# A change to a kernel

A Trainium2 kernel in raw Bass. Each change is traced through the code before it is run; then its result is given, and at the end why.

## The inputs

From the reference program:

~~~python
kernel_name = 'mk_gnn_resnorm_d1_gnn_r32_2a2f4e'
_drawn_inputs = setup_inputs
def setup_inputs(seed: int=0):
    np.random.seed(seed)
    _w = jnp.asarray
    def _rec_inputs():
        import jax
        import jax.numpy as jnp
        _gk = jax.random.key(seed)
        x = -0.000202 + 1 * jax.random.normal(jax.random.fold_in(_gk, 1), (50000, 64), jnp.float32)
        _s = jax.random.randint(jax.random.fold_in(_gk, 2), (25000,), 0, 50000, jnp.int32)
        _d = jax.random.randint(jax.random.fold_in(_gk, 3), (25000,), 0, 50000, jnp.int32)
        _loop = jnp.arange(50000, dtype=jnp.int32)
        src = jnp.concatenate([_s, _d, _loop])
        dst = jnp.concatenate([_d, _s, _loop])
        _o = jnp.argsort(dst, stable=True)
        src = src[_o]
        dst = dst[_o]
        return (x, src, dst)
    x, src, dst = _rec_inputs()
    def _L0_gnn_setup():
        import jax, jax.numpy as jnp
        import numpy as np
        N_NODES = 3125
        N_EDGES = 50000
        D = 64
        def _ngcf_conv(x, W1, W2, src, dst, n_nodes):
            ones = jnp.ones(src.shape[0], dtype=x.dtype)
            deg_out = jnp.clip(jax.ops.segment_sum(ones, src, num_segments=n_nodes), 1.0)
            deg_in = jnp.clip(jax.ops.segment_sum(ones, dst, num_segments=n_nodes), 1.0)
            norm = jax.lax.rsqrt(deg_out[src] * deg_in[dst])
            h_src = x[src]
            h_dst = x[dst]
            msg = (h_src @ W1 + h_src * h_dst @ W2) * norm[:, None]
            agg = jax.ops.segment_sum(msg, dst, num_segments=n_nodes)
            return x @ W1 + agg
        key = jax.random.key(seed)
        ks = jax.random.split(key, 8)
        s = 1.0 / np.sqrt(D)
        return {'x': jax.random.normal(ks[0], (N_NODES, D), dtype=jnp.float32), 'edge_src': jax.random.randint(ks[1], (N_EDGES,), 0, N_NODES, dtype=jnp.int32), 'edge_dst': jax.random.randint(ks[2], (N_EDGES,), 0, N_NODES, dtype=jnp.int32), 'W1_1': jax.random.normal(ks[3], (D, D), dtype=jnp.float32) * s, 'W2_1': jax.random.normal(ks[4], (D, D), dtype=jnp.float32) * s, 'W1_2': jax.random.normal(ks[5], (D, D), dtype=jnp.float32) * s, 'W2_2': jax.random.normal(ks[6], (D, D), dtype=jnp.float32) * s}
    _L0_gnn_all = _L0_gnn_setup()
    _L0_gnn_in = {k: v for k, v in _L0_gnn_all.items() if k in ('W1_1', 'W2_1', 'W1_2', 'W2_2')}
    del _L0_gnn_all
    return {'x': x, 'src': src, 'dst': dst, 'L0_gnn_W1_1': _L0_gnn_in['W1_1'], 'L0_gnn_W2_1': _L0_gnn_in['W2_1'], 'L0_gnn_W1_2': _L0_gnn_in['W1_2'], 'L0_gnn_W2_2': _L0_gnn_in['W2_2']}
def setup_inputs(seed=0):
    import zlib
    import numpy as np
    out = dict(_drawn_inputs(seed))
    spreads = {}
    factors = {}
    for name, (base, spread) in spreads.items():
        noise = np.random.default_rng([zlib.crc32(name.encode()), seed]).standard_normal(out[name].shape)
        drawn = base * np.exp(spread * noise) if base else spread * noise
        out[name] = jnp.asarray(drawn.astype(out[name].dtype))
    for name, factor in factors.items():
        out[name] = (out[name] * factor).astype(out[name].dtype)
    return out
~~~

## The kernel

This version passes the check below. Parts that the changes do not touch are left out, as marked.

~~~python
from contextlib import ExitStack
import numpy as np
import concourse.bass as bass
from concourse import mybir
P = 128
N_NODES, D, N_EDGES = 50000, 64, 100000
EPS = 1e-5
F32 = mybir.dt.float32
I32 = mybir.dt.int32
F16 = mybir.dt.float16
BF16 = mybir.dt.bfloat16
ALU = mybir.AluOpType
ACT = mybir.ActivationFunctionType
AX = mybir.AxisListType
TILES = 392
FULL_TILES = N_NODES // P
LAST_ROWS = N_NODES - FULL_TILES * P
ROW = D + 1
CAP = 130
REACH = 384
CHUNKS = 398
LOW = 1024
def band(c):
    return range(max(0, (P * c - REACH) // CAP + 1), min(TILES - 1, (P * c + P - 1) // CAP) + 1)
RUN = 8 * P
EB = RUN // P
EP = -(-N_EDGES // RUN)
RAWS = EP * EB
LAST_RUN = N_EDGES - (EP - 1) * RUN
FULL_RUNS = 96
NO_EDGE = 65536
SHIFT = TILES
WIN = 7
BACK = 3
FRAME_PS = [14] * 6 + [8, 4, 2]
FRAME_P0 = [sum(FRAME_PS[:k]) for k in range(len(FRAME_PS) + 1)]
FRAMES = len(FRAME_PS)
FRAME_TILE = [4 * p for p in FRAME_P0]
FRAME_SHIFT = [round((FRAME_TILE[k] + FRAME_TILE[k + 1]) / 2 * (CAP - P) / P) for k in range(FRAMES)]
SPAN = 64
PIECES = [(k, b, 4) for k in range(7) for b in (0, 4)] + [(7, 0, 8), (8, 0, 8)]
LAST_PIECE = [max(i for i, p in enumerate(PIECES) if p[0] == k) for k in range(FRAMES)]
NORM_FRAMES = [1, 3, 5, 6, 7, 8]
NORM_END = [FRAME_TILE[k + 1] - BACK for k in NORM_FRAMES[:-1]] + [TILES]
NORM_TILES = [(a, b) for a, b in zip([0] + NORM_END, NORM_END)]
X_FIRST = 99
X_LOADS = [(a, a + 33) for a in range(0, X_FIRST, 33)] + [(a, min(a + 42, FULL_TILES)) for a in range(X_FIRST, FULL_TILES, 42)]
assert EP == sum(FRAME_PS) and EP == FULL_RUNS + 2 and X_LOADS[-1][1] == FULL_TILES
def top(a):
    return a.bitcast(BF16).rearrange("p (d two) -> p d two", two=2)[:, :, 1]
def prepare(nc, x, src, dst, tables, keepers):
    k = keepers
    with ExitStack() as ctx:
        def sb(name, shape, dt=F32):
            return ctx.enter_context(nc.sbuf_tensor("a_" + name, shape, dt))
        def sem(name):
            return ctx.enter_context(nc.semaphore("a_" + name))
        flat = k.xh[:, :, :].rearrange("p t d -> p (t d)")
        at = [X_FIRST * ROW]
        def scratch(width=RUN, dt=F32):
            a = flat[0:EP, at[0]:at[0] + width]
            at[0] += width
            return a if dt is F32 else a.bitcast(dt)
# ... lines 64 to 81 left out
        root, square = sb("root", [P, TILES]), sb("square", [P, TILES])
        row_f = sb("row_f", [P, CHUNKS])
        zero, nil = sb("zero", [1, ROW]), sb("nil", [P, 4 * SPAN], F16)
        bank = [ctx.enter_context(nc.psum_tensor(f"a_bank{i}", [P, 512], F32)) for i in range(8)]
# ... lines 86 to 91 left out
        hots_made, spread_made, piece_placed, added = sem("hots_made"), sem("spread_made"), sem("piece_placed"), sem("added")
# ... lines 93 to 100 left out
        ARRAYS = [lane, col, stile, slane, low, number_h]
        COPIES = {0: lane_t, 2: value_t[0], 3: value_t[1], 4: value_t[2], 5: value_t[3]}
        FRAME_BANK = [0, 1, 2, 3, 4, 5, 6, 0, 1]
        def by_raw(a, f, b0=0, n=EB):
            return a[:, :].rearrange("q (b p) -> q b p", b=EB)[:, b0:b0 + n, FRAME_P0[f]:FRAME_P0[f + 1]]
        def frame(f):
            return bank[FRAME_BANK[f]][:, 0:4 * SPAN].rearrange("p (a c) -> p a c", a=4)
# ... lines 108 to 114 left out
            def load(i):
                a, b = X_LOADS[i]
                sp.dma_start(k.xh[:, a:b, 0:D], x_full[:, a:b, :]).then_inc(x_in[i], 16)
# ... lines 118 to 143 left out
        def _(pool):
            G = nc.gpsimd
# ... lines 146 to 166 left out
            G.tensor_scalar(number_h, number, float(LOW), 1.0 / 64, ALU.add, ALU.mult).then_inc(number_made, 1)
            G.iota(win_s[:, :, :], pattern=[[1, WIN + max(FRAME_SHIFT)], [0, FRAME_PS[0]]], base=-BACK, channel_multiplier=0, **free).then_inc(consts, 1)
            G.iota(win_n[:, :, :], pattern=[[1, WIN], [0, FRAME_PS[0]]], base=-BACK - SHIFT, channel_multiplier=0, **free).then_inc(consts, 1)
            G.affine_select(out=step16[:, :], in_=step16[:, :], compare_op=ALU.not_equal, fill=64.0,
# ... lines 171 to 181 left out
        def _(pe):
            def array(a):
                for b in range(EB):
                    last = nc.tensor.transpose(half(a)[:, b * EP:(b + 1) * EP], ARRAYS[a][:, b * P:(b + 1) * P], ident16[0:EP, 0:EP])
                last.then_inc(turned, 1)
            pe.wait_ge(base_made, 1)
            pe.wait_ge(built, 3)
            nc.tensor.transpose(bank[6][0:1, 0:EP], base[:, RUN - 1:RUN], k.ident[0:EP, 0:EP]).then_inc(base_up, 1)
            pe.wait_ge(carry_made, 1)
            nc.tensor.matmul(bank[7][0:EP, 0:1], carry_row[0:1, 0:EP], k.ones[0:1, 0:1], start=True, stop=True).then_inc(carry_down, 1)
            pe.wait_ge(consts, 1)
            for a in range(5):
# ... lines 194 to 197 left out
            def clear(f):
                if f in (0, 7):
                    pe.wait_ge(copied, 1)
                elif f in (1, 8):
                    pe.wait_ge(rel_made, 1)
                elif f < 6:
                    pe.wait_ge(copied, f)
                if f >= 7:
                    pe.wait_ge(added, f - 6)
                nc.tensor.matmul(frame(f), nil[:, 0:P], nil[:, :].rearrange("p (a c) -> p a c", a=4), start=True, stop=False, skip_group_check=True)
            def place(i):
                f, b0, nb = PIECES[i]
                if i == 0 or PIECES[i - 1][0] != f:
                    clear(f)
                    pe.wait_ge(spread_made, f + 1)
                pe.wait_ge(hots_made, i + 1)
                n = FRAME_PS[f]
                for b in range(b0, b0 + nb):
# ... lines 216 to 220 left out
            def differ(n):
                a, b = NORM_TILES[n]
                pe.wait_ge(number16_made, n + 1)
                if n == 0:
                    pe.wait_ge(consts, 7)
                nc.tensor.matmul(bank[7][:, a:b], step16[:, :], k.number16[:, a + 1:b + 1], start=True, stop=False, skip_group_check=True)
                nc.tensor.matmul(bank[7][:, a:b], wrap16[:, :], k.number16[:, a:b], start=False, stop=True, skip_group_check=True).then_inc(differed, 1)
            for i in range(len(PIECES)):
                place(i)
# ... lines 230 to 235 left out
        def _(act):
            A = nc.scalar.activation
            rows = src[0:FULL_RUNS * RUN].rearrange("(p j) -> p j", j=RUN)
            act.dma_start(s_i[0:FULL_RUNS, :], rows).then_inc(src_in, 16)
            act.wait_ge(padded, 2)
            act.dma_start(s_i[FULL_RUNS:FULL_RUNS + 1, :], src[FULL_RUNS * RUN:(FULL_RUNS + 1) * RUN].unsqueeze(0)).then_inc(src_in, 16)
            act.dma_start(s_i[EP - 1:EP, 0:LAST_RUN], src[(EP - 1) * RUN:N_EDGES].unsqueeze(0)).then_inc(src_in, 16)
            def copy(a):
                act.wait_ge(turned, a + 1)
                A(COPIES[a][:, :], half(a)[:, 0:RAWS], ACT.Copy).then_inc(copied, 1)
# ... lines 246 to 249 left out
            act.wait_ge(ints_made, 2)
            A(col, col_i, ACT.Copy, scale=1.0 / P).then_inc(halves_made, 1)
            copy(0)
            act.wait_ge(ints_made, 3)
# ... lines 254 to 267 left out
        def _(dve):
            V = nc.vector
            n = [0]
            def step(ins):
                n[0] += 1
                ins.then_inc(made, 1)
                dve.wait_ge(made, n[0])
# ... lines 275 to 277 left out
            V.memset(nil[:, :], 0.0)
            V.memset(k.xh[:, FULL_TILES:TILES, :], 0.0).then_inc(tail_made, 1)
            V.memset(k.eps[:, :], EPS)
            V.memset(k.tally[:, :], 0.0)
# ... lines 282 to 293 left out
            step(V.scalar_tensor_tensor(ahead, tile_i, float(CAP), kb, ALU.mult, ALU.subtract))
            V.tensor_tensor_scan(base, ahead, ahead, 0.0, ALU.max, ALU.max).then_inc(base_made, 1)
            dve.wait_ge(src_in, 48)
            V.tensor_tensor(is_self, s_i, own, ALU.is_equal)
            dve.wait_ge(base_up, 1)
            step(V.tensor_copy(base_row[:, :], bank[6][0:1, 0:EP]))
            V.tensor_tensor_scan(carry_row[:, 1:EP + 1], base_row[:, :], base_row[:, :], 0.0, ALU.max, ALU.max).then_inc(carry_made, 1)
            step(V.tensor_tensor(step_up, after, own, ALU.subtract))
            step(V.scalar_tensor_tensor(drop_i, step_up, 0.0, is_self, ALU.not_equal, ALU.mult))
# ... lines 303 to 311 left out
            V.tensor_single_scalar(low_i, own, LOW - 1, op=ALU.bitwise_and).then_inc(ints_made, 1)
            def hots(i):
                f, b0, nb = PIECES[i]
                if i >= 3:
                    dve.wait_ge(piece_placed, i - 2)
                w = FRAME_PS[f]
                V.tensor_tensor(hot[i % 3][:, :, 0:nb * w].rearrange("q l (b p) -> q l b p", b=nb), lanes[:, :, 0:w].unsqueeze(2).to_broadcast([P, P, nb, w]),
                                by_raw(lane_t, f, b0, nb).unsqueeze(1).to_broadcast([P, P, nb, w]), ALU.is_equal).then_inc(hots_made, 1)
            def spreads(f):
                w = FRAME_PS[f]
# ... lines 322 to 333 left out
            def add(f):
                dve.wait_ge(piece_placed, LAST_PIECE[f] + 1)
                t = FRAME_TILE[f]
                m = 4 * FRAME_PS[f] + WIN - 1
                s = k.grid[:, :, t + FRAME_SHIFT[f]:t + FRAME_SHIFT[f] + m]
                V.tensor_tensor(s, s, frame(f)[:, 0:3, 0:m], ALU.add)
                V.tensor_tensor(node_grid[:, t:t + m], node_grid[:, t:t + m], frame(f)[:, 3, 0:m], ALU.add).then_inc(added, 1)
                dve.wait_ge(added, f + 1)
            def degrees(i):
                a, b = NORM_TILES[i]
                dve.wait_ge(differed, i + 1)
                V.tensor_scalar(k.deg[:, a:b], bank[7][:, a:b], 2.0, 1.0, ALU.add, ALU.max).then_inc(deg_made, 1)
            def norms(i):
                a, b = NORM_TILES[i]
                r, q, d = root[:, a:b], square[:, a:b], k.deg[:, a:b]
                dve.wait_ge(root_made, i + 1)
                step(V.reciprocal(r, r))
                step(V.tensor_tensor(q, r, r, ALU.mult))
                step(V.tensor_tensor(q, q, d, ALU.mult))
                step(V.tensor_scalar(q, q, -0.5, 1.5, ALU.mult, ALU.add))
                V.tensor_tensor(k.xh[:, a:b, D], r, q, ALU.mult).then_inc(norm_made, 1)
            def row_numbers(a, b):
                step(V.scalar_tensor_tensor(row_f[:, a:b], k.grid[:, 1, BACK + a:BACK + b], float(TILES), k.grid[:, 0, BACK + a:BACK + b], ALU.mult, ALU.add))
                step(V.tensor_scalar(row_f[:, a:b], row_f[:, a:b], float(-TILES), 0.0, ALU.add, ALU.max))
                V.tensor_single_scalar(k.row_i[:, a:b], row_f[:, a:b], float(P * TILES), op=ALU.min)
            V.tensor_reduce(k.extreme[0:EP, 1:2], step_up, AX.X, ALU.min).then_inc(checked, 1)
            step(V.scalar_tensor_tensor(is_self, base, carry[:, :], ahead, ALU.max, ALU.subtract))
            V.tensor_reduce(k.extreme[0:EP, 0:1], is_self, AX.X, ALU.max).then_inc(checked, 1)
            dve.wait_ge(copied, 1)
            dve.wait_ge(consts, 5)
# ... lines 364 to 396 left out
            row_numbers(CHUNKS - 40, CHUNKS)
            degrees(5)
            norms(4)
            norms(5)
BATCH = [8] * 49 + [4, 2]
FIRST = [sum(BATCH[:b]) for b in range(len(BATCH) + 1)]
BATCHES = len(BATCH)
GROUP = [(t, t + 8) for t in range(0, TILES - 8, 8)] + [(TILES - 8, TILES - 4), (TILES - 4, TILES)]
GROUPS = len(GROUP)
GN = 8
RING = 4
BANKS = 3
COUNTED = [[b for b in range(BATCHES) if (b % 4 == 3) == l] for l in range(2)]
assert FIRST[-1] == CHUNKS
def batch_of(chunk):
    return max(b for b in range(BATCHES) if FIRST[b] <= chunk)
BEGINS = [CAP * a // P for a, _ in GROUP]
ENDS = [batch_of(min(CHUNKS - 1, (CAP * (b - 1) + REACH - 1) // P)) for _, b in GROUP]
GROUP_OF = [g for g, (a, b) in enumerate(GROUP) for _ in range(a, b)]
def ended(s):
    return [g for g in range(GROUPS) if ENDS[g] == s]
def layer(nc, l, x, out, tables, flag, keepers):
    k = keepers
    with ExitStack() as ctx:
        def sb(name, shape, dt=F32):
            return ctx.enter_context(nc.sbuf_tensor(f"c{l}_" + name, shape, dt))
        def sem(name):
            return ctx.enter_context(nc.semaphore(f"c{l}_" + name))
        def ps(name, shape):
            return ctx.enter_context(nc.psum_tensor(f"c{l}_" + name, shape, F32))
# ... lines 427 to 430 left out
        hot_l, hot_t = sb("hot_l", [P, 8, P], F16), sb("hot_t", [P, 8, TILES], F16)
# ... lines 432 to 441 left out
        p_sum = [ps(f"sum{i}", [P, GN, D]) for i in range(BANKS)]
        p_out = [ps(f"out{i}", [P, GN, D]) for i in range(2)]
        p_turn = [ps(f"turn{i}", [P, 4, P]) for i in range(2)]
        split, sel_made, summed, own_made, scaled_made, sums_made, uv_made, turned, uvt_made, multiplied = (sem(n) for n in (
            "split", "sel_made", "summed", "own_made", "scaled_made", "sums_made", "uv_made", "turned", "uvt_made", "multiplied"))
        rows_scaled, rest_made, y_made, step_made = (sem(n) for n in ("rows_scaled", "rest_made", "y_made", "step_made"))
        z_made, total_made, centred, squared, var_made, std_made, rstd_made = (sem(n) for n in (
            "z_made", "total_made", "centred", "squared", "var_made", "std_made", "rstd_made"))
        hots_made, counted, cleared = sem("hots_made"), sem("counted"), sem("cleared")
        tally_made, tallied = sem("tally_made"), sem("tallied")
        gathered = [sem(f"gathered{j}") for j in range(RING)]
        stored, res_in = [sem(f"stored{j}") for j in range(2)], [sem(f"res_in{j}") for j in range(3)]
        block = ctx.enter_context(nc.Block())
        x_full = x[0:FULL_TILES * P, :].rearrange("(t p) d -> p t d", p=P)
        out_full = out[0:FULL_TILES * P, :].rearrange("(t p) d -> p t d", p=P)
        parts = yr if l == 0 else rows
        part_ring = (2, RING)[l]
        STEPS = range(BATCHES + 5)
        def done(eng, s, v):
            if v > 0:
                eng.wait_ge(s, v)
        def landed(eng, b):
            eng.wait_ge(gathered[b % RING], 16 * sum(BATCH[b % RING:b + 1:RING]))
        def wide(g):
            return GROUP[g][1] - GROUP[g][0]
        @block.sync
        def _(sp):
            if l == 1:
                sp.wait_ge(cleared, 1)
            table1 = tables[1][1:1 + P * TILES, :].rearrange("(p t) d -> p t d", p=P)
            stores = [0, 0]
            def fetch(g):
                a, b = GROUP[g]
                done(sp, z_made, g - 2)
                n = min(b, FULL_TILES) - a
                sp.dma_start(res[:, g % 3, 0:n], x_full[:, a:a + n, :]).then_inc(res_in[g % 3], 16)
                if b > FULL_TILES:
                    sp.dma_start(res[0:LAST_ROWS, g % 3, n], x[FULL_TILES * P:N_NODES, :]).then_inc(res_in[g % 3], 16)
            def store(g):
                a, b = GROUP[g]
                sp.wait_ge(y_made, g + 1)
                stores[g % 2] += 1
                if l == 0:
                    sp.dma_start(table1[:, a:b, :], y[:, g % 2, 0:b - a]).then_inc(stored[g % 2], 16)
                    return
                n = min(b, FULL_TILES) - a
                sp.dma_start(out_full[:, a:a + n, :], y[:, g % 2, 0:n]).then_inc(stored[g % 2], 16)
                if b > FULL_TILES:
                    stores[g % 2] += 1
                    sp.dma_start(out[FULL_TILES * P:N_NODES, :], y[0:LAST_ROWS, g % 2, n]).then_inc(stored[g % 2], 16)
            for s in STEPS:
                if l == 1:
                    for g in ended(s):
                        fetch(g)
                for g in ended(s - 2 - 2 * l):
                    store(g)
            for j in range(2):
                sp.wait_ge(stored[j], 16 * stores[j])
        @block.gpsimd
        def _(pool):
            for b in range(BATCHES):
                done(pool, (rows_scaled, summed)[l], b - RING + 1)
                for i in range(BATCH[b]):
                    c = FIRST[b] + i
                    nc.gpsimd.indirect_dma_start(out=rows[:, b % RING, i], out_offset=None, in_=tables[l],
                                                 in_offset=bass.IndirectOffsetOnAxis(ap=k.row_i[:, c:c + 1], axis=0)).then_inc(gathered[b % RING], 16)
        @block.tensor
        def _(pe):
# ... lines 510 to 513 left out
                    c = FIRST[b] + i
                    for g in range(GROUPS):
                        if BEGINS[g] == c:
                            done(pe, uv_made, g - BANKS + 1)
                    for n, t in enumerate(band(c)):
                        g = GROUP_OF[t]
                        first = c == BEGINS[g] and t == GROUP[g][0]
                        for q, part in enumerate((top(parts[:, b % part_ring, i]), top(rest[:, b % 2, i]), lo[:, b % 2, i])):
                            last = nc.tensor.matmul(p_sum[g % BANKS][:, t - GROUP[g][0], :], sel[:, b % 2, i, n * P:(n + 1) * P], part,
                                                    start=first and q == 0, stop=q == 2, skip_group_check=True)
                last.then_inc(summed, 1)
            def count(b):
                pe.wait_ge(hots_made, COUNTED[l].index(b) + 1)
                for i in range(BATCH[b]):
                    last = nc.tensor.matmul(k.p_count[:, 0:TILES], hot_l[:, i], hot_t[:, i], start=l == 0 and b == COUNTED[0][0] and i == 0,
                                            stop=l == 1 and b == COUNTED[1][-1] and i == BATCH[b] - 1, skip_group_check=True)
                last.then_inc(counted, 1)
            def multiply(g):
                pe.wait_ge(uvt_made, g + 1)
                done(pe, (y_made, z_made)[l], g - 1)
                for n in range(wide(g)):
                    last = nc.tensor.matmul(p_out[g % 2][:, n, :], uvt[:, g % 2, n, :], k.wcat[:, l, :], start=True, stop=True)
                last.then_inc(multiplied, 1)
            def turn(g):
                pe.wait_ge(uv_made, g + 1)
                done(pe, uvt_made, g)
                for n in range(wide(g)):
                    last = nc.tensor.transpose(p_turn[n // 4][:, n % 4, :], uv[:, g % 2, n].rearrange("p a d -> p (a d)"), k.ident[:, :])
                last.then_inc(turned, 1)
            for s in STEPS:
                if s < BATCHES:
                    add_up(s)
                for g in ended(s - 2):
                    multiply(g)
                for g in ended(s - 1):
                    turn(g)
                if s in COUNTED[l]:
                    count(s)
            if l == 1:
                pe.wait_ge(tally_made, 1)
                nc.tensor.matmul(k.p_count[0:1, 400:404], k.ones[:, :], k.tally[:, :], start=True, stop=True).then_inc(tallied, 1)
        @block.scalar
        def _(act):
            A = nc.scalar.activation
            def add_own(g):
                a, b = GROUP[g]
                done(act, sums_made, g - 1)
                for t in range(a, b):
                    last = A(own[:, g % 2, t - a, :], k.xh[:, t, 0:D], ACT.Copy, scale=k.xh[:, t, D:ROW])
                last.then_inc(own_made, 1)
            def scale(g):
                a, b = GROUP[g]
                act.wait_ge(sums_made, g + 1)
                for t in range(a, b):
                    last = A(p_sum[g % BANKS][:, t - a, :], p_sum[g % BANKS][:, t - a, :], ACT.Copy, scale=k.xh[:, t, D:ROW])
                last.then_inc(scaled_made, 1)
            def turned_back(g):
                act.wait_ge(turned, g + 1)
                done(act, multiplied, g - 1)
                w = wide(g)
                for h in range(0, w, 4):
                    last = A(uvt[:, g % 2, h:h + 4, :], p_turn[h // 4][:, :, :], ACT.Copy)
                last.then_inc(uvt_made, 1)
            def relu(g):
                a, b = GROUP[g]
                act.wait_ge(multiplied, g + 1)
                A(k.xh[:, a:b, 0:D], p_out[g % 2][:, 0:b - a, :], ACT.Relu)
                done(act, stored[g % 2], 16 * (g // 2))
                for t in range(a, b):
                    last = A(y[:, g % 2, t - a, :], p_out[g % 2][:, t - a, :], ACT.Relu, scale=k.xh[:, t, D:ROW])
                last.then_inc(y_made, 1)
            def square(g):
                act.wait_ge(centred, g + 1)
                done(act, var_made, g)
                A(sq[:, 0:wide(g)], z[:, g % 4, 0:wide(g)], ACT.Square).then_inc(squared, 1)
            def deviate(g):
                act.wait_ge(var_made, g + 1)
                A(std[:, g % 4], var[:, g % 4], ACT.Sqrt, bias=k.eps[:, :], scale=1.0 / D).then_inc(std_made, 1)
            def normalize(g):
                act.wait_ge(rstd_made, g + 1)
                done(act, stored[g % 2], 16 * (g // 2))
                for n in range(wide(g)):
                    last = A(y[:, g % 2, n, :], z[:, g % 4, n, :], ACT.Copy, scale=rstd[:, g % 4, n:n + 1])
                last.then_inc(y_made, 1)
            for s in STEPS:
                if l == 1:
                    for g in ended(s - 4):
                        deviate(g)
                for g in ended(s - 1):
                    scale(g)
                for g in ended(s):
                    add_own(g)
                if l == 1:
                    for g in ended(s - 4):
                        normalize(g)
                    for g in ended(s - 3):
                        square(g)
                else:
                    for g in ended(s - 2):
                        relu(g)
                for g in ended(s - 1):
                    turned_back(g)
        @block.vector
        def _(dve):
            V = nc.vector
            n_steps = [0]
            def step(ins):
                n_steps[0] += 1
                ins.then_inc(step_made, 1)
                dve.wait_ge(step_made, n_steps[0])
            def select(b):
                done(dve, summed, b - 1)
                for i in range(BATCH[b]):
                    c = FIRST[b] + i
                    t, w = band(c)[0], P * len(band(c))
                    a = P * t % LOW
                    last = V.tensor_scalar(sel[:, b % 2, i, 0:w], k.place[:, a:a + w], k.grid[:, 2, BACK + c:BACK + c + 1], None, ALU.is_equal)
                last.then_inc(sel_made, 1)
            def cut(b):
                n, j = BATCH[b], b % 2
                landed(dve, b)
                done(dve, summed, b - 1)
                whole = parts[:, b % part_ring, 0:n]
                if l == 0:
                    V.tensor_tensor(whole, rows[:, b % RING, 0:n, 0:D], rows[:, b % RING, 0:n, D:ROW].to_broadcast([P, n, D]), ALU.mult).then_inc(rows_scaled, 1)
                    dve.wait_ge(rows_scaled, b + 1)
                high = whole.rearrange("p c d -> p (c d)")
                V.tensor_tensor(rest[:, j, 0:n].rearrange("p c d -> p (c d)"), high, top(high), ALU.subtract).then_inc(rest_made, 1)
                dve.wait_ge(rest_made, b + 1)
                low = rest[:, j, 0:n].rearrange("p c d -> p (c d)")
                V.tensor_tensor(lo[:, j, 0:n].rearrange("p c d -> p (c d)"), low, top(low), ALU.subtract).then_inc(split, 1)
            def hots(b):
                i = COUNTED[l].index(b)
                n, c = BATCH[b], FIRST[b]
                done(dve, counted, i)
                for m in range(n):
                    slot = slice(BACK + c + m, BACK + c + m + 1)
                    V.tensor_scalar(hot_l[:, m], k.place[:, 0:P], k.grid[:, 1, slot], None, ALU.is_equal)
                    last = V.tensor_scalar(hot_t[:, m], k.place[:, 0:TILES], k.grid[:, 0, slot], None, ALU.is_equal)
                last.then_inc(hots_made, 1)
            def join(g):
                w, bank = wide(g), p_sum[g % BANKS]
                dve.wait_ge(own_made, g + 1)
                dve.wait_ge(summed, ENDS[g] + 1)
                V.tensor_tensor(bank[:, 0:w], bank[:, 0:w], own[:, g % 2, 0:w], ALU.add).then_inc(sums_made, 1)
            def products(g):
                a, b = GROUP[g]
                w, j, bank = b - a, g % 2, p_sum[g % BANKS]
                h = k.xh[:, a:b, 0:D]
                dve.wait_ge(scaled_made, g + 1)
                done(dve, turned, g - 1)
                V.tensor_tensor(uv[:, j, 0:w, 0, :], bank[:, 0:w], h, ALU.add)
                V.tensor_tensor(uv[:, j, 0:w, 1, :], bank[:, 0:w], h, ALU.mult).then_inc(uv_made, 1)
            def centre(g):
                w, j, r = wide(g), g % 4, g % 3
                dve.wait_ge(multiplied, g + 1)
                dve.wait_ge(res_in[r], 16 * (g // 3 + 1) + 16 * (g == GROUPS - 1))
                done(dve, y_made, g - 3)
                V.tensor_tensor(z[:, j, 0:w], res[:, r, 0:w], p_out[g % 2][:, 0:w], ALU.add).then_inc(z_made, 1)
                dve.wait_ge(z_made, g + 1)
                V.tensor_reduce(total[:, j, 0:w], z[:, j, 0:w], AX.X, ALU.add).then_inc(total_made, 1)
                dve.wait_ge(total_made, g + 1)
                V.scalar_tensor_tensor(z[:, j, 0:w], total[:, j, 0:w].unsqueeze(2).to_broadcast([P, w, D]), -1.0 / D, z[:, j, 0:w],
                                       ALU.mult, ALU.add).then_inc(centred, 1)
            def vary(g):
                w, j = wide(g), g % 4
                dve.wait_ge(squared, g + 1)
                V.tensor_reduce(var[:, j, 0:w], sq[:, 0:w], AX.X, ALU.add).then_inc(var_made, 1)
            def deviate(g):
                dve.wait_ge(std_made, g + 1)
                V.reciprocal(rstd[:, g % 4], std[:, g % 4]).then_inc(rstd_made, 1)
            def check():
                V.tensor_scalar(checks[:, 0:1], k.extreme[:, 0:1], float(REACH - 1), None, ALU.is_gt)
                V.tensor_scalar(checks[:, 1:2], k.extreme[:, 1:2], 0.0, None, ALU.is_lt)
                V.tensor_scalar(filled[:, :], k.grid[:, 2, BACK:BACK + CHUNKS], 1.0, None, ALU.is_ge)
                step(V.tensor_scalar(here[:, :], k.number16[:, 1:TILES + 1], 0.0, None, ALU.is_gt))
                V.tensor_reduce(k.tally[:, 0:1], checks[:, :], AX.X, ALU.add)
                V.tensor_reduce(k.tally[:, 1:2], filled[:, :], AX.X, ALU.add)
                V.tensor_reduce(k.tally[:, 2:3], here[:, :], AX.X, ALU.add)
            def verdict():
                dve.wait_ge(counted, len(COUNTED[1]))
                V.memset(differs[:, FULL_TILES:TILES], 0.0)
                step(V.scalar_tensor_tensor(differs[:, 0:FULL_TILES], k.p_count[:, 0:FULL_TILES], 1.0, k.deg[:, 0:FULL_TILES], ALU.add, ALU.not_equal))
                last = slice(FULL_TILES, FULL_TILES + 1)
                step(V.scalar_tensor_tensor(differs[0:LAST_ROWS, last], k.p_count[0:LAST_ROWS, last], 1.0, k.deg[0:LAST_ROWS, last], ALU.add, ALU.not_equal))
                V.tensor_reduce(k.tally[:, 3:4], differs[:, :], AX.X, ALU.add).then_inc(tally_made, 1)
            def verdict_end():
                dve.wait_ge(tallied, 1)
                step(V.tensor_copy(totals[:, :], k.p_count[0:1, 400:404]))
                for c, want in enumerate((0, N_EDGES - N_NODES, N_NODES, 0)):
                    last = V.tensor_scalar(bad[:, c:c + 1], totals[:, c:c + 1], float(want), None, ALU.not_equal)
                step(last)
                step(V.tensor_reduce(totals[:, 0:1], bad[:, :], AX.X, ALU.add))
                V.tensor_copy(flag[:, :], totals[:, 0:1])
            if l == 0:
                check()
            else:
                V.memset(std[:, :, :], 1.0)
                V.memset(var[:, :, :], 1.0)
                V.memset(res[:, :, :, :], 0.0).then_inc(cleared, 1)
            select(0)
            for s in STEPS:
                if l == 1:
                    for g in ended(s - 4):
                        vary(g)
                for g in ended(s - 1):
                    join(g)
                if s < BATCHES:
                    cut(s)
                if s + 1 < BATCHES:
                    select(s + 1)
                if l == 1:
                    for g in ended(s - 4):
                        deviate(g)
                for g in ended(s - 1):
                    products(g)
                if s in COUNTED[l]:
                    hots(s)
                if l == 1:
                    for g in ended(s - 2):
                        centre(g)
            if l == 1:
                verdict()
                verdict_end()
GP = 125
G_CHUNKS = N_EDGES // GP
G_TILES = N_NODES // GP
G_GROUP = 8
G_GROUPS = G_TILES // G_GROUP
assert G_CHUNKS * GP == N_EDGES and G_GROUPS * G_GROUP * GP == N_NODES
G_DRAM = {"g_table": (N_NODES, D), "g_hidden": (N_NODES, D), "g_sums": (N_NODES + GP, D),
          "g_deg0": (N_NODES + GP, 1), "g_deg1": (N_NODES + GP, 1)}
def general_path(nc, x, src, dst, weights, out, dram, run_if):
    with ExitStack() as ctx:
        def sb(name, shape, dt=F32):
            return ctx.enter_context(nc.sbuf_tensor("g_" + name, shape, dt))
        def sem(name):
            return ctx.enter_context(nc.semaphore("g_" + name))
        ident, before = sb("ident", [GP, GP]), sb("before", [GP, GP])
# ... lines 753 to 764 left out
        mean, var, std, rstd = (sb(n, [GP, G_GROUP]) for n in ("mean", "var", "std", "rstd"))
        res = sb("res", [GP, G_GROUP, D])
        p_row = ctx.enter_context(nc.psum_tensor("g_p_row", [GP, 512], F32))
        p_sum = ctx.enter_context(nc.psum_tensor("g_p_sum", [GP, 512], F32))
        p_turn = [ctx.enter_context(nc.psum_tensor(f"g_p_turn{h}", [P, 512], F32)) for h in range(2)]
        p_out = ctx.enter_context(nc.psum_tensor("g_p_out", [GP, 512], F32))
# ... lines 771 to 775 left out
        multiplied, act_made, centred, squared = sem("multiplied"), sem("act_made"), sem("centred"), sem("squared")
# ... lines 777 to 783 left out
        PASSES = [(src, dram["g_deg0"], False), (dst, dram["g_deg1"], False),
                  (dst, dram["g_sums"], True), (dst, dram["g_sums"], True)]
        @block.sync
        def _(sp):
            with run_if(sp):
# ... lines 789 to 791 left out
                def keys(n):
                    with sp.Fori(0, G_CHUNKS) as c:
                        sp.dma_start(key_i[:, :], PASSES[n][0][bass.ds(c * GP, GP)].unsqueeze(1)).then_inc(key_in, 16)
                        sp.dma_start(from_i[:, :], src[bass.ds(c * GP, GP)].unsqueeze(1)).then_inc(key_in, 16)
                        sp.wait_ge(added, 16 * c + 16 * (1 + n * G_CHUNKS))
                        sp.nop(nofuse=True)
# ... lines 798 to 809 left out
                for l in range(2):
# ... lines 811 to 813 left out
                    with sp.Fori(0, G_GROUPS) as g:
                        sp.dma_start(xg[:, :, :], (xv if l == 0 else hv)[:, part(g), :]).then_inc(group_in, 16)
                        sp.dma_start(res[:, :, :], xv[:, part(g), :]).then_inc(group_in, 16)
                        sp.dma_start(sg[:, :, :], sv[:, part(g), :]).then_inc(group_in, 16)
                        sp.wait_ge(group_made, g + (1 + done))
                        sp.dma_start((tv if l == 0 else ov)[:, part(g), :], yg[:, :, :]).then_inc(group_out, 16)
                        if l == 0:
                            sp.dma_start(hv[:, part(g), :], zg[:, :, :]).then_inc(hidden_out, 16)
                            sp.wait_ge(hidden_out, 16 * g + 16)
                            sp.nop(nofuse=True)
                        sp.wait_ge(group_out, 16 * g + 16 * (1 + done))
                        sp.nop(nofuse=True)
        @block.gpsimd
        def _(pool):
            with run_if(pool):
# ... lines 829 to 837 left out
                def clear_sums():
                    with pool.Fori(0, G_GROUPS) as g:
                        pool.dma_start(sv[:, bass.ds(g * G_GROUP, G_GROUP), :],
                                       zero[:, :].rearrange("p (t d) -> p t d", d=D)).then_inc(cleared, 16)
# ... lines 842 to 848 left out
                for n, (_, into, gather) in enumerate(PASSES):
# ... lines 850 to 854 left out
                    with pool.Fori(0, G_CHUNKS) as c:
                        if gather:
                            pool.wait_ge(key_in, 32 * c + 32 * (1 + done))
                            pool.nop(nofuse=True)
                            pool.wait_ge(group_out, 16 * G_GROUPS * (n - 1))
                            pool.indirect_dma_start(out=rows[:, :], out_offset=None, in_=dram["g_table"],
                                                    in_offset=bass.IndirectOffsetOnAxis(ap=from_i[:, :], axis=0)).then_inc(gathered, 16)
                        pool.wait_ge(total_made, c + (1 + done))
                        pool.nop(nofuse=True)
                        pool.indirect_dma_start(out=into, out_offset=bass.IndirectOffsetOnAxis(ap=to_i[:, :], axis=0),
                                                in_=total[:, 0:D if gather else 1], in_offset=None, compute_op=ALU.add).then_inc(added, 16)
                        pool.wait_ge(added, 16 * c + 16 * (1 + done))
                        pool.nop(nofuse=True)
        @block.tensor
        def _(pe):
            with run_if(pe):
                pe.wait_ge(consts, 6)
                pe.wait_ge(w_in, 64)
                def edges(n):
                    done, gather = n * G_CHUNKS, PASSES[n][2]
                    with pe.Fori(0, G_CHUNKS) as c:
                        pe.wait_ge(key_spread, c + (1 + done))
                        nc.tensor.matmul(p_row[:, 0:GP], key_b[:, :], ident[:, :], start=True, stop=True).then_inc(key_turned, 1)
                        pe.wait_ge(same_made, c + (1 + done))
                        if gather:
                            pe.wait_ge(gathered, 16 * c + 16 * (1 + (n - 2) * G_CHUNKS))
                            nc.tensor.matmul(p_sum[:, 0:D], same[:, :], rows[:, :], start=True, stop=True).then_inc(summed, 1)
                        else:
                            nc.tensor.matmul(p_sum[:, 0:1], same[:, :], ones[:, :], start=True, stop=True).then_inc(summed, 1)
                edges(0)
                edges(1)
                for l in range(2):
                    edges(2 + l)
                    with pe.Fori(0, G_GROUPS) as g:
# ... lines 889 to 894 left out
                        for t in range(G_GROUP):
                            last = nc.tensor.matmul(p_out[:, t * D:(t + 1) * D], uvt[:, t, :], wcat[:, l, :], start=True, stop=True)
                        last.then_inc(multiplied, 1)
        @block.scalar
        def _(act):
            with run_if(act):
                act.wait_ge(deg_made, 1)
                nc.scalar.activation(root[:, :, :], deg[:, :, :], ACT.Sqrt).then_inc(rooted, 1)
                for l in range(2):
                    with act.Fori(0, G_GROUPS) as g:
# ... lines 905 to 908 left out
                        if l == 1:
                            act.wait_ge(centred, g + 1)
                            nc.scalar.activation(sq[:, :, :], zg[:, :, :], ACT.Square).then_inc(squared, 1)
                            act.wait_ge(var_made, g + 1)
                            nc.scalar.activation(std[:, :], var[:, :], ACT.Sqrt, bias=eps[:, :], scale=1.0 / D).then_inc(std_made, 1)
        @block.vector
        def _(dve):
            with run_if(dve):
                V = nc.vector
# ... lines 918 to 923 left out
                def stepper(base, per_round, i):
                    n = [0]
                    def step(ins):
                        n[0] += 1
                        ins.then_inc(made, 1)
                        dve.wait_ge(made, i * per_round + (base + n[0]))
                    return step, n
                def edges(n):
                    done, gather = n * G_CHUNKS, PASSES[n][2]
                    K = 8
                    with dve.Fori(0, G_CHUNKS) as c:
                        step, k = stepper(count[0], K, c)
                        dve.wait_ge(key_in, 32 * c + 32 * (1 + done))
                        step(V.tensor_copy(key[:, :], key_i[:, :]))
                        V.tensor_copy(key_b[:, :], key[:, :].to_broadcast([GP, GP])).then_inc(key_spread, 1)
                        step(V.tensor_tensor(shifted[:, :], key[:, :], spare[:, :], ALU.subtract))
                        dve.wait_ge(key_turned, c + (1 + done))
                        step(V.tensor_scalar(same[:, :], p_row[:, 0:GP], key[:, :], None, ALU.is_equal))
                        V.tensor_copy(total[:, 0:1], ones[:, :]).then_inc(same_made, 1)
# ... lines 943 to 946 left out
                        step(V.tensor_copy(to_i[:, :], to_f[:, :]))
                        dve.wait_ge(summed, c + (1 + done))
                        w = D if gather else 1
                        V.tensor_copy(total[:, 0:w], p_sum[:, 0:w]).then_inc(total_made, 1)
                        assert k[0] == K
                    count[0] += K * G_CHUNKS
                def spread(k, g):
                    return norm[:, k, bass.ds(g * G_GROUP, G_GROUP)].unsqueeze(2).to_broadcast([GP, G_GROUP, D])
# ... lines 955 to 967 left out
                with dve.Fori(0, G_GROUPS) as g:
                    dve.wait_ge(group_in, 16 * g + 16)
                    V.tensor_tensor(yg[:, :, :], xg[:, :, :], spread(0, g), ALU.mult).then_inc(group_made, 1)
                for l in range(2):
                    edges(2 + l)
                    K = 3 if l == 0 else 7
# ... lines 974 to 1000 left out
    def __init__(k, keep, ctx, weights):
        k.weights = weights
        k.ident, k.ones, k.eps = (keep(n, [P, w], F32, ctx) for n, w in (("ident", P), ("ones", 1), ("eps", 1)))
        k.place = keep("place", [P, LOW + 4 * P], F16, ctx)
        k.wcat = keep("wcat", [2 * D, 2, D], F32, ctx)
        k.grid = keep("grid", [P, 3, CHUNKS + 10], F32, ctx)
        k.row_i = keep("row_i", [P, CHUNKS], I32, ctx)
        k.number16 = keep("number16", [P, TILES + 1], F16, ctx)
        k.deg = keep("deg", [P, TILES], F32, ctx)
        k.extreme, k.tally = keep("extreme", [P, 2], F32, ctx), keep("tally", [P, 4], F32, ctx)
        k.xh = keep("xh", [P, TILES, ROW], F32, ctx)
INPUTS = ["x", "src", "dst", "L0_gnn_W1_1", "L0_gnn_W2_1", "L0_gnn_W1_2", "L0_gnn_W2_2"]
def build(nc, x, src, dst, weights, out, dram):
    tables = [dram["table0"], dram["table1"]]
    with ExitStack() as last:
        def keep(name, shape, dt=F32, stack=last):
            return stack.enter_context(nc.sbuf_tensor("k_" + name, shape, dt))
        flag = keep("flag", [1, 1], I32)
        with ExitStack() as ctx:
            k = Kept(keep, ctx, weights)
            prepare(nc, x, src, dst, tables, k)
            k.p_count = ctx.enter_context(nc.psum_tensor("k_p_count", [P, 512], F32))
            for l in range(2):
                layer(nc, l, x, out, tables, flag, k)
        def if_needed(eng):
            return eng.If(eng.value_load(flag[0:1, 0:1]) > 0)
        general_path(nc, x, src, dst, weights, out, dram, if_needed)
def kernel(**inputs):
# ... lines 1029 to 1032 left out
    for name in INPUTS:
        a = np.ascontiguousarray(inputs[name])
        arrays["in_" + name] = a
        aps[name] = nc.dram_tensor("in_" + name, a.shape, mybir.dt.from_np(a.dtype), kind="ExternalInput").ap()
    out = nc.dram_tensor("out", (N_NODES, D), F32, kind="ExternalOutput").ap()
    dram = {n: nc.dram_tensor(n, s, F32, kind="Internal").ap()
# ... lines 1039 to 1043 left out
~~~

## The check

Each version is built for the chip and then run in the instruction-level simulator with its race detector on. The run must end, and the outputs must be finite and agree with the reference within bounds. A version can fail by a data race, a semaphore race, a deadlock, NaN or inf, wrong values, a read of memory that it has not written, or a refusal by the build. The simulator fills memory that was never written with NaN and refuses most reads of bytes that still belong to an earlier tile.

## Change 1, to the kernel above

~~~diff
--- before.py
+++ after.py
@@ -406,7 +406,14 @@
 GN = 8
 RING = 4
 BANKS = 3
-COUNTED = [[b for b in range(BATCHES) if (b % 4 == 3) == l] for l in range(2)]
+COUNTED = [[b for b in range(48) if b % 4 != 3], [b for b in range(48) if b % 4 == 3] + [48, 49, 50]]
+COUNT_AT = [{b: b for b in COUNTED[0] if b < 45}, {b: b for b in COUNTED[1] if b < 45}]
+for l, late in enumerate(([45, 46], [47, 48, 49, 50])):
+    for i, b in enumerate(late):
+        COUNT_AT[l][3 + 8 * i if l == 0 else 5 + 8 * i] = b
+COUNTS = [[COUNT_AT[l][s] for s in sorted(COUNT_AT[l])] for l in range(2)]
+END_GROUPS = (GROUPS - 2, GROUPS - 1)
+assert sorted(COUNTS[0] + COUNTS[1]) == list(range(BATCHES))
 assert FIRST[-1] == CHUNKS
 def batch_of(chunk):
     return max(b for b in range(BATCHES) if FIRST[b] <= chunk)
@@ -456,7 +463,7 @@
         out_full = out[0:FULL_TILES * P, :].rearrange("(t p) d -> p t d", p=P)
         parts = yr if l == 0 else rows
         part_ring = (2, RING)[l]
-        STEPS = range(BATCHES + 5)
+        STEPS = range(BATCHES + 6)
         def done(eng, s, v):
             if v > 0:
                 eng.wait_ge(s, v)
@@ -493,7 +500,7 @@
                 if l == 1:
                     for g in ended(s):
                         fetch(g)
-                for g in ended(s - 2 - 2 * l):
+                for g in ended(s - 2 - 3 * l):
                     store(g)
             for j in range(2):
                 sp.wait_ge(stored[j], 16 * stores[j])
@@ -523,10 +530,10 @@
                                                     start=first and q == 0, stop=q == 2, skip_group_check=True)
                 last.then_inc(summed, 1)
             def count(b):
-                pe.wait_ge(hots_made, COUNTED[l].index(b) + 1)
+                pe.wait_ge(hots_made, COUNTS[l].index(b) + 1)
                 for i in range(BATCH[b]):
-                    last = nc.tensor.matmul(k.p_count[:, 0:TILES], hot_l[:, i], hot_t[:, i], start=l == 0 and b == COUNTED[0][0] and i == 0,
-                                            stop=l == 1 and b == COUNTED[1][-1] and i == BATCH[b] - 1, skip_group_check=True)
+                    last = nc.tensor.matmul(k.p_count[:, 0:TILES], hot_l[:, i], hot_t[:, i], start=l == 0 and b == COUNTS[0][0] and i == 0,
+                                            stop=l == 1 and b == COUNTS[1][-1] and i == BATCH[b] - 1, skip_group_check=True)
                 last.then_inc(counted, 1)
             def multiply(g):
                 pe.wait_ge(uvt_made, g + 1)
@@ -547,8 +554,8 @@
                     multiply(g)
                 for g in ended(s - 1):
                     turn(g)
-                if s in COUNTED[l]:
-                    count(s)
+                if s in COUNT_AT[l]:
+                    count(COUNT_AT[l][s])
             if l == 1:
                 pe.wait_ge(tally_made, 1)
                 nc.tensor.matmul(k.p_count[0:1, 400:404], k.ones[:, :], k.tally[:, :], start=True, stop=True).then_inc(tallied, 1)
@@ -578,6 +585,8 @@
                 a, b = GROUP[g]
                 act.wait_ge(multiplied, g + 1)
                 A(k.xh[:, a:b, 0:D], p_out[g % 2][:, 0:b - a, :], ACT.Relu)
+                if g in END_GROUPS:
+                    return
                 done(act, stored[g % 2], 16 * (g // 2))
                 for t in range(a, b):
                     last = A(y[:, g % 2, t - a, :], p_out[g % 2][:, t - a, :], ACT.Relu, scale=k.xh[:, t, D:ROW])
@@ -598,19 +607,21 @@
             for s in STEPS:
                 if l == 1:
                     for g in ended(s - 4):
+                        square(g)
+                    for g in ended(s - 5):
                         deviate(g)
                 for g in ended(s - 1):
-                    scale(g)
+                    if g not in END_GROUPS:
+                        scale(g)
+                if l == 0:
+                    for g in ended(s - 2):
+                        relu(g)
                 for g in ended(s):
                     add_own(g)
                 if l == 1:
-                    for g in ended(s - 4):
-                        normalize(g)
-                    for g in ended(s - 3):
-                        square(g)
-                else:
-                    for g in ended(s - 2):
-                        relu(g)
+                    for g in ended(s - 5):
+                        if g not in END_GROUPS:
+                            normalize(g)
                 for g in ended(s - 1):
                     turned_back(g)
         @block.vector
@@ -643,7 +654,7 @@
                 low = rest[:, j, 0:n].rearrange("p c d -> p (c d)")
                 V.tensor_tensor(lo[:, j, 0:n].rearrange("p c d -> p (c d)"), low, top(low), ALU.subtract).then_inc(split, 1)
             def hots(b):
-                i = COUNTED[l].index(b)
+                i = COUNTS[l].index(b)
                 n, c = BATCH[b], FIRST[b]
                 done(dve, counted, i)
                 for m in range(n):
@@ -656,6 +667,23 @@
                 dve.wait_ge(own_made, g + 1)
                 dve.wait_ge(summed, ENDS[g] + 1)
                 V.tensor_tensor(bank[:, 0:w], bank[:, 0:w], own[:, g % 2, 0:w], ALU.add).then_inc(sums_made, 1)
+            def norms(g):
+                a, b = GROUP[g]
+                return k.xh[:, a:b, D:ROW].to_broadcast([P, b - a, D])
+            def scale(g):
+                bank = p_sum[g % BANKS][:, 0:wide(g)]
+                dve.wait_ge(sums_made, g + 1)
+                V.tensor_tensor(bank, bank, norms(g), ALU.mult).then_inc(scaled_made, 1)
+            def scaled_rows(g):
+                w = wide(g)
+                dve.wait_ge(multiplied, g + 1)
+                done(dve, stored[g % 2], 16 * (g // 2))
+                V.scalar_tensor_tensor(y[:, g % 2, 0:w], p_out[g % 2][:, 0:w], 0.0, norms(g), ALU.max, ALU.mult).then_inc(y_made, 1)
+            def normalize(g):
+                w, j = wide(g), g % 4
+                dve.wait_ge(rstd_made, g + 1)
+                done(dve, stored[g % 2], 16 * (g // 2))
+                V.tensor_tensor(y[:, g % 2, 0:w], z[:, j, 0:w], rstd[:, j, 0:w].unsqueeze(2).to_broadcast([P, w, D]), ALU.mult).then_inc(y_made, 1)
             def products(g):
                 a, b = GROUP[g]
                 w, j, bank = b - a, g % 2, p_sum[g % BANKS]
@@ -691,7 +719,7 @@
                 V.tensor_reduce(k.tally[:, 1:2], filled[:, :], AX.X, ALU.add)
                 V.tensor_reduce(k.tally[:, 2:3], here[:, :], AX.X, ALU.add)
             def verdict():
-                dve.wait_ge(counted, len(COUNTED[1]))
+                dve.wait_ge(counted, len(COUNTS[1]))
                 V.memset(differs[:, FULL_TILES:TILES], 0.0)
                 step(V.scalar_tensor_tensor(differs[:, 0:FULL_TILES], k.p_count[:, 0:FULL_TILES], 1.0, k.deg[:, 0:FULL_TILES], ALU.add, ALU.not_equal))
                 last = slice(FULL_TILES, FULL_TILES + 1)
@@ -713,25 +741,32 @@
                 V.memset(res[:, :, :, :], 0.0).then_inc(cleared, 1)
             select(0)
             for s in STEPS:
-                if l == 1:
-                    for g in ended(s - 4):
-                        vary(g)
+                if s < BATCHES:
+                    cut(s)
                 for g in ended(s - 1):
                     join(g)
-                if s < BATCHES:
-                    cut(s)
+                    if g in END_GROUPS:
+                        scale(g)
                 if s + 1 < BATCHES:
                     select(s + 1)
                 if l == 1:
-                    for g in ended(s - 4):
+                    for g in ended(s - 5):
                         deviate(g)
+                        if g in END_GROUPS:
+                            normalize(g)
                 for g in ended(s - 1):
                     products(g)
-                if s in COUNTED[l]:
-                    hots(s)
-                if l == 1:
+                if s in COUNT_AT[l]:
+                    hots(COUNT_AT[l][s])
+                if l == 0:
                     for g in ended(s - 2):
+                        if g in END_GROUPS:
+                            scaled_rows(g)
+                else:
+                    for g in ended(s - 3):
                         centre(g)
+                    for g in ended(s - 4):
+                        vary(g)
             if l == 1:
                 verdict()
                 verdict_end()
~~~

### Trace

1. Hunks in diff order.
 - `COUNTED`, `COUNT_AT`, `COUNTS`, `END_GROUPS`: the batch-to-step schedule of the count matmuls (`hot_l`, `hot_t`, `k.p_count`, `hots_made`, `counted`).
 - `STEPS` grows by one, and layer 1 stores move to `s - 5`.
 - `count`, `hots`, `verdict`: indices come from `COUNTS`.
 - ACT: `relu` returns early for END_GROUPS; `square` runs at s-4, `deviate` and `normalize` at s-5, `scale` skips END_GROUPS, `relu` precedes `add_own`.
 - DVE: new `scale`, `scaled_rows`, `normalize` (on `p_sum`, `p_out`, `y`, `z`, `rstd`, with `scaled_made`, `y_made`); `cut` precedes `join`; `centre` moves to s-3, `vary` goes last.

2. Sizes. BATCHES = 51, FIRST[49..51] = 392, 396, 398, and GROUPS = 50. ENDS[g] comes from (1040g+1293)//128: g=0 gives 10, batch 1; g=47 gives 391, batch 48. g=48 gives 50693//128 = 396, batch 50; g=49 is capped at 397, batch 50. So `ended(s)` is [s-1] for 1..48, [] at 49 and [48, 49] at 50. END_GROUPS are these last two. The latest use is 50+5 = 55; `range(57)` reaches 56.

3. Does the count schedule lose or repeat a batch? Layer 0 keeps b%4 != 3 below 45 and puts 45, 46 at steps 3, 11, which are free there. Layer 1 keeps 3..43 (11 batches) and puts 47..50 at 5, 13, 21, 29, also free. Together they are 0..50, so the assert holds. Hots read `k.grid`, finished in `prepare`, so an early step may count batch 45. The first matmul is batch 0 of layer 0 with start; no other count matmul has it. The last of layer 1 is batch 43, and `verdict` waits for 15 = 11+4. PE and DVE walk the same step order. Closed.

4. Does `cut` before `join` close a cycle? `cut(s)` waits on gathers and `summed` s-1, that is `add_up(s-2)`. `join(g)` at step s waits on `summed` s and ACT's `add_own` of step s-1. Neither needs the other. Lines of `add_up` are partly left out; its printed wait `done(pe, uv_made, g - BANKS + 1)` for g=49, beginning in chunk 394 (batch 49), needs products(46), DVE step 48. No cycle.

5. Middle trip, layer 0, `relu` before `add_own` at s=20: relu(17) waits `multiplied` 18, PE step 20, behind add_up(20) and uvt_made 18 from ACT step 19. add_up(20) needs cut(20), first in DVE's step. add_own(19) is needed only by join(19) in DVE step 21. products(18) needs ACT scale(18), ahead of relu. Open chain, no hang.

6. Middle trip, layer 1, s=20: square(15) waits centred 16 (centre(15), DVE step 19) and var_made 15 (vary(14), step 19). ACT deviate(14) waits var_made 15, already met. DVE deviate(14) waits std_made 15; normalize(14) waits rstd_made 15 and store(12), which SP issues at step 18. vary(15) follows square(15). fetch(19) waits z_made 17 = centre(16), the end of DVE step 20; its consumer centre(19) is at step 23. multiply(17) waits z_made 16 = centre(15), step 19. centre(16) waits y_made 13, normalize(12), ACT step 18, so the four z slots suffice. Closed.

7. Last trips, layer 1. At step 50 fetch(48) and fetch(49) need centre(45) and centre(46), DVE steps 49 and 50. Multiply(48), (49) at 52 need centre(46), (47), steps 50 and 51. Centre(48), (49) run at 53; `res_in` for 49 asks 16·17+16 = 288, and its slot got 17 first DMAs plus the remainder DMA. Square(48), (49) at 54: the second waits var_made 49, and DVE's vary(48) needs only the first. Step 55: ACT deviate(48), (49); DVE deviate, normalize for each. normalize(49) waits stored[1] ≥ 384, through store(47) at SP step 53. No cycle.

8. Two engines now increment `y_made` and `scaled_made`. Can an early DVE increment stand in for ACT's? Layer 1: store(47) waits y_made 48. DVE normalize(48) needs std_made 49 from ACT deviate(48), behind ACT normalize(47) on a queue that the Trainium skill's PSUM page calls strict FIFO. Layer 0: scaled_rows(48) needs multiplied 49, hence uvt_made 49 from ACT's step 51, behind relu(47) at step 50. `scaled_made`: DVE products(47) has waited for 48, all ACT's, before DVE scale(48). Every increment has one place in the order.

9. Operands and hazards of the new DVE instructions. `norms(g)` broadcasts [P,4,1] to [P,4,64], the form that `cut` also uses. `scale` and `scaled_rows` take one PSUM tensor and one SBUF tensor, within the one-PSUM-input limit, and PSUM output is fp32. Sources: `k.xh` column D is written by prepare for tiles 0..391; `rstd` by deviate, guarded by rstd_made; z through centred, square, vary, deviate. scale waits sums_made, products waits scaled_made. max(x,0)·norm equals Relu(norm·x) with a positive norm. y slots wait for stores 46 and 47. rstd and std slots of g-4 are released through ACT's normalize before deviate(g).

10. Layer 0, step 52. ACT runs relu(48): `A(k.xh[:, a:b, 0:D], p_out[g % 2][:, 0:b - a, :], ACT.Relu)`. DVE runs scaled_rows(48), reading the same `p_out[0]`. Both wait `multiplied` 49. Is this a conflict? Values: both are reads and neither changes the bank; relu writes columns 0..63 of `k.xh` rows, DVE reads column 64, disjoint bytes. No PE write follows in p_out[0] in this layer, and layer 1 is another Block. Bank: the Trainium skill's PSUM page says ScalarE-read against VectorE-read on one bank and quadrant raises a collision on the chip. Nothing orders the pair, so that hazard is real on hardware. Groups 48 and 49 each have it. In terms of memory contents it is read against read, which a detector looking for a write would not report. Whether this checker reports read pairs is not shown, so the item remains open.

11. Weighing. Counting, ring depths, semaphore order, endings and operands all close. The one exposed place is step 10, the riskiest new access: both engines' reads of `p_out` released by `multiplied` 49. No write reaches those bytes until the layer ends. If read pairs are counted as a bank conflict, the version fails as a data race; otherwise no fault is found. A pass is the likelier forecast, with B as the alternative.

Verdict before the run: it passes the check (chance of passing: 66 in 100).

### Result

The version failed with a data race.

~~~text
PsumBankConflict: PSUM bank conflict (core 0): DVE READ(c0_out0) and the earlier Activation READ(c0_out0) both use PSUM bank 4, partitions 0-31, and nothing orders them: the earlier instruction is Activation instruction #1333 and engine DVE is only synchronized with Activation instructions through #1331.
Prior Instruction I-10471 : ACT Activation wait:S[c0_multiplied]>=49 out=[dt.float32@k_xh_set+24960:[[25480, 128], [65, 4], [1, 64]]] in=[dt.float32@c0_out0_set:[[512, 128], [1, 256]], 0, 1, 0] func=ActivationFunctionType.Relu 
Current Instruction I-12251 : DVE TensorScalarPtr wait:S[c0_stored0]>=384 out=[dt.float32@c0_y_set:[[1024, 128], [1, 256]]] in=[dt.float32@c0_out0_set:[[512, 128], [1, 256]], 0, dt.float32@k_xh_set+25024:[[25480, 128], [65, 4], [0, 64]]] op0=AluOpType.max reverse0=False op1=AluOpType.mult reverse1=False apply_transpose=False is_tensor_scalar_addr=False is_scalar_tensor_tensor=True is_tensor_tensor_scan=False negate_second_output=False  update:S[c0_y_made]++1
~~~

## Trying a fix

Step 10 found it: the Activation READ is `relu(48)`, the DVE READ is `scaled_rows(48)`, both on `c0_out0`, bank 4, after `multiplied` 49. Group 49 repeats it on `p_out[1]`. A semaphore from each final `relu` must release the matching `scaled_rows`.

~~~diff
--- before.py
+++ after.py
@@ -453,4 +453,5 @@
             "split", "sel_made", "summed", "own_made", "scaled_made", "sums_made", "uv_made", "turned", "uvt_made", "multiplied"))
         rows_scaled, rest_made, y_made, step_made = (sem(n) for n in ("rows_scaled", "rest_made", "y_made", "step_made"))
+        relu_made = sem("relu_made")
         z_made, total_made, centred, squared, var_made, std_made, rstd_made = (sem(n) for n in (
             "z_made", "total_made", "centred", "squared", "var_made", "std_made", "rstd_made"))
@@ -585,6 +586,7 @@
                 a, b = GROUP[g]
                 act.wait_ge(multiplied, g + 1)
-                A(k.xh[:, a:b, 0:D], p_out[g % 2][:, 0:b - a, :], ACT.Relu)
+                last = A(k.xh[:, a:b, 0:D], p_out[g % 2][:, 0:b - a, :], ACT.Relu)
                 if g in END_GROUPS:
+                    last.then_inc(relu_made, 1)
                     return
                 done(act, stored[g % 2], 16 * (g // 2))
@@ -678,4 +680,5 @@
                 w = wide(g)
                 dve.wait_ge(multiplied, g + 1)
+                dve.wait_ge(relu_made, g - END_GROUPS[0] + 1)
                 done(dve, stored[g % 2], 16 * (g // 2))
                 V.scalar_tensor_tensor(y[:, g % 2, 0:w], p_out[g % 2][:, 0:w], 0.0, norms(g), ALU.max, ALU.mult).then_inc(y_made, 1)
~~~

`scaled_rows` 48 and 49 now wait for `relu_made` 1 and 2, so each bank read follows the Activation read. Neither `relu` waits for a `scaled_rows`, so no cycle arises. One semaphore per layer is added. The main remaining risk is a later fault in layer 1's moved schedule, which the first stop may have hidden; its waits close in the recount, so a pass is likely. Chance of passing: 88 in 100.

The patched version passed the check.

The run confirms that the `relu_made` waits order both pairs of reads and that no second fault was hidden behind them; the patched version was not run on a chip. The patch cures the fault. It gives up only the overlap of the two reads of `p_out` in groups 48 and 49, and keeps the split of work. Issuing that Relu on DVE as well would be another place to mend.

## Why change 1 failed

The deciding rule is on the Trainium skill's PSUM page: two engines on one bank and quadrant at once collide, reads against reads included. A shared wait on the producing matmuls does not keep two consumers apart. Before the change ACT alone read `p_out` in layer 0, both times within `relu`. A chip is exposed too: that page measured ScalarE-read with VectorE-read raising `PSUM_COLLISION`, mostly with wrong data. Whether these two instructions overlap in time on a chip was not run.

The trace in hindsight. Step 10 found the exact pair, group and bank, and cited the skill's rule that read against read collides. It then left the item open, leaning on "read against read, which a detector looking for a write would not report". That assumed an ordinary memory-race detector, while the PSUM page states the hazard by bank and quadrant whatever the access kind. With nothing ordering the pair, the forecast should have been a data race. Step 11 repeated the error by resting on "No write reaches those bytes".

Step 9 listed guards for `scaled_rows` operands but only counted PSUM inputs, leaving the bank's other reader to step 10. Step 6 says that `y_made` 13 makes "the four z slots suffice"; `done(dve, y_made, g - 3)` for g = 16 does give 13, so that holds. The patched version ran to the end, which bears out the closed verdicts of steps 4 to 7 on deadlock.

To carry over. When a change moves one of two accesses of a PSUM bank to another engine, check that a semaphore wait, direct or through a chain of waits, orders the two; a shared wait on the producer does not, and on PSUM two unordered accesses of one bank and quadrant by different engines conflict even when both are reads.
